# A change to a kernel

A Trainium2 kernel in raw Bass. Each change is traced through the code before it is run; then its result is given, and at the end why.

## The inputs

From the reference program:

~~~python
kernel_name = 'mk_gps_d2_gnn_r16_dc8b11'
~~~

The reference program's inputs, by name, type and shape:

~~~text
x: float32 [6250, 256]
src: int32 [106250]
dst: int32 [106250]
edge_attr_4: float32 [106250, 4]
edge_attr_8: float32 [106250, 8]
node_vec1: float32 [6250, 1]
L0_gnn_W: float32 [256, 256]
L0_gnn_att_src: float32 [4, 64]
L0_gnn_att_dst: float32 [4, 64]
L0_gnn_bias: float32 [256]
L0_mix_w_qkv: float32 [256, 768]
L0_mix_b_qkv: float32 [768]
L0_mix_kln_g: float32 [32]
L0_mix_kln_b: float32 [32]
L0_mix_vln_g: float32 [32]
L0_mix_vln_b: float32 [32]
L0_mix_w1: float32 [256, 256]
L0_mix_b1: float32 [256]
L0_mix_w2: float32 [256, 256]
L0_mix_b2: float32 [256]
L0_ffn_Wr: float32 [256, 8]
L0_ffn_br: float32 [8]
L0_ffn_W1: float32 [8, 256, 512]
L0_ffn_b1: float32 [8, 512]
L0_ffn_W2: float32 [8, 512, 256]
L0_ffn_b2: float32 [8, 256]
L0_ffn_gamma: float32 [256]
L0_ffn_beta: float32 [256]
L1_gnn_sc_w0: float32 [64, 64]
L1_gnn_sc_w1: float32 [64, 64]
L1_gnn_lin1_w0: float32 [64, 64]
L1_gnn_lin1_w1: float32 [64, 64]
L1_gnn_fc_w1: float32 [8, 64]
L1_gnn_fc_w2: float32 [64, 256]
L1_gnn_lin2_w00: float32 [64, 64]
L1_gnn_lin2_w01: float32 [64, 64]
L1_gnn_lin2_w10: float32 [64, 64]
L1_gnn_lin2_w11: float32 [64, 64]
L1_mix_Wqkv: float32 [1536, 256]
L1_mix_Wout: float32 [256, 512]
L1_mix_bout: float32 [256]
L1_ffn_attention_mask: float32 [8, 1, 1, 256]
L1_ffn_wr: float32 [256, 1]
L1_ffn_br: float32 [1]
L1_ffn_w1: float32 [256, 1024]
L1_ffn_b1: float32 [1024]
L1_ffn_w2: float32 [1024, 256]
L1_ffn_b2: float32 [256]
~~~

## The kernel

This version passes the check below. Parts that the changes do not touch are left out, as marked.

~~~python
from contextlib import ExitStack, contextmanager
import concourse.bass as bass
from concourse import mybir
F32 = mybir.dt.float32
I32 = mybir.dt.int32
BF16 = mybir.dt.bfloat16
U32 = mybir.dt.uint32
U16 = mybir.dt.uint16
ALU = mybir.AluOpType
ACT = mybir.ActivationFunctionType
AX = mybir.AxisListType
N = 6250
C = 256
R = 125
TILES = N // R
CH = 2 * R
CHUNKS = N // CH
E = 106250
P = 128
# ... lines 20 to 29 left out
NB = 2
# ... lines 31 to 52 left out
def sweep(eng, n, body, m=2, ahead=1):
    for u in range(m):
        body(u, u % m, u, u)
    blocks = (n - ahead - m) // m
    with eng.Fori(1, blocks + 1) as k:
        for r in range(m):
            body(k * m + r, r, m, m * blocks + m - 1)
    for u in range(m + m * blocks, n):
        body(u, u % m, u, u)
# ... lines 62 to 88 left out
def hold(eng, sem, value):
    eng.wait_ge(sem, value)
    eng.nop(nofuse=True)
# ... lines 92 to 104 left out
        last = nc.vector.tensor_scalar(xn[:, t, :], x[:, t, :], rn[:, t, 0:1], rn[:, t, 1:2], ALU.mult, ALU.add)
    return last
def front0(env, acc, den, iota, adst_all):
    nc, a, sem, ident, ones, stats = (env[k] for k in ("nc", "a", "sem", "ident", "ones", "stats"))
# ... lines 109 to 111 left out
    with ExitStack() as ctx:
        sb = lambda n, s, d=F32: ctx.enter_context(nc.sbuf_tensor("f0_" + n, s, d))
        pb = lambda n, s: ctx.enter_context(nc.psum_tensor("f0_" + n, s, F32))
# ... lines 115 to 132 left out
        pT, pH, pX = pb("pT", [128, 2, 512]), pb("pH", [128, 2, 512]), pb("pX", [P, NB, 512])
# ... lines 134 to 138 left out
        s_var, s_rstd, s_rn, s_xn, s_T, s_xnT, s_h, s_hrow = (
            sem("f0_" + n) for n in ("var", "rstd", "scales", "xn", "transposed", "xnT", "h", "hrow"))
        s_sx = [sem(f"f0_store_xnT{i}") for i in range(4)]
        s_st = [sem(f"f0_store_tab{i}") for i in range(4)]
        with nc.Block() as block:
# ... lines 144 to 156 left out
                def step(u, s, lo, hi):
                    if lo >= 4:
                        sp.wait_ge(s_xn, u - 3)
                    load(u, s)
                    if lo == 3:
                        edges(0, "dst", s_dst)
                        sp.dma_start(tailM[:, :], a["dst"][FULL * GE:E].rearrange("(o e) -> o e", o=1)).then_inc(s_dst, 16)
                    if lo == 5:
                        edges(1, "src", s_src)
                    if lo >= 5:
                        store(u - 5, (s - 5) % 4)
# ... lines 168 to 183 left out
                def step(u, s, lo, hi):
                    hold(pool, s_var, u + 1)
                    nc.gpsimd.tensor_tensor(out=rn[:, s % 2, :, 0], in0=ve[:, s % 2, :], in1=mhalf[:, :], op=ALU.pow)\
                      .then_inc(s_rstd, 1)
                    if hi < 12 or lo == CHUNKS - 1:
                        n = min(lo, 12)
                        end = NPAD if n == 12 else n * ZC + ZC
                        nc.gpsimd.memset(acc[:, :, n * ZC:end], 0.0)
                        nc.gpsimd.memset(den[:, n * ZC:end], 0.0)
# ... lines 193 to 270 left out
            def _(act):
# ... lines 272 to 299 left out
                def rows(u, s, lo):
                    if lo >= 4:
                        hold(act, s_st[s], (u // 4) * 32)
                    for t in range(2):
                        hold(act, s_h, 2 * u + t + 1)
                        nc.scalar.copy(hrow[:, s, t, :], pH[0:R, t, 0:C + 8])
                        nc.scalar.copy(adst_all[:, bass.ds(2 * u + t, 1), :], pH[0:R, t:t + 1, C:C + 8]).then_inc(s_hrow, 1)
                def step(u, s, lo, hi):
                    normalize(u, s, lo)
                    if lo >= 1:
                        turn(u - 1, (s - 1) % 4, lo - 1)
                    if lo >= 2:
                        rows(u - 2, (s - 2) % 4, lo - 2)
                    if lo == 7:
                        ranges()
                    if lo == 11:
                        ranges_back()
                    if lo == CHUNKS - 1:
                        turn(u, s, lo)
                        rows(u - 1, (s - 1) % 4, lo)
                        rows(u, s, lo)
                        act.drain()
                chunks_unrolled(act, step)
            @block.tensor
            def _(pe):
                def transposes(u, s, lo):
# ... lines 326 to 332 left out
                    last.then_inc(s_T, 1)
# ... lines 334 to 352 left out
                def step(u, s, lo, hi):
                    if lo == 6:
                        indices(0)
                    if lo == 8:
                        indices(1)
                    transposes(u, s % 2, lo)
                    if lo == 1:
                        pe.wait_ge(s_wga, 1)
                    if lo >= 1:
                        products(u - 1, (s - 1) % 4, lo - 1)
                    if lo == CHUNKS - 1:
                        products(u, s, lo)
# ... lines 365 to 389 left out
def edges0(env, acc, den, pI, adst_all):
    nc, a, sem, ident, ones = (env[k] for k in ("nc", "a", "sem", "ident", "ones"))
# ... lines 392 to 395 left out
    with ExitStack() as ctx:
        sb = lambda n, s, d=F32: ctx.enter_context(nc.sbuf_tensor("e0_" + n, s, d))
        pb = lambda n, s: ctx.enter_context(nc.psum_tensor("e0_" + n, s, F32))
# ... lines 399 to 413 left out
        pT = pb("pT", [128, 1024])
        pE = pb("pE", [P, 512])
        pU = pb("pU", [128, 2, 512])
        pKV, pS = pb("pKV", [128, 512]), pb("pS", [128, 512])
# ... lines 418 to 421 left out
        s_ix, s_oh, s_T, s_ohT, s_E, s_lg, s_ed, s_p, s_ohp, s_acc, s_add = (
# ... lines 423 to 440 left out
        s_blank, s_zd, s_ew, s_kw, s_wo, s_t1, s_tc1 = (
            sem("ahead_" + n) for n in ("blank", "zeros", "weights", "key_weights", "out_weights", "turned", "copied"))
# ... lines 443 to 445 left out
        def one_pass():
            with nc.Block() as block:
                @block.gpsimd
                def _(pool):
                    def step(g, s, lo, hi, k):
                        hold(pool, s_ix, g + 1)
                        for j in range(GT):
                            nc.gpsimd.indirect_dma_start(
                                out=rows[:, s, j, :], out_offset=None, in_=env["tab0"],
                                in_offset=bass.IndirectOffsetOnAxis(ap=ix[:, s, j:j + 1], axis=0))\
                              .then_inc(s_gat[s], 16)
                    blocks(pool, step)
                @block.sync
                def _(sp):
# ... lines 460 to 478 left out
                    def fold_weights():
                        sp.dma_start(w1[:, :, :], a["L0_mix_w1"].rearrange("(k p) n -> p k n", p=128)).then_inc(s_ew, 16)
                        sp.dma_start(b1c[:, :], a["L0_mix_b1"].rearrange("(k p) -> p k", p=128)).then_inc(s_ew, 16)
                        sp.dma_start(gk[:, 0, :], a["L0_mix_kln_g"].rearrange("(o d) -> o d", o=1).broadcast_to([128, HD]))\
                          .then_inc(s_ew, 16)
                        sp.dma_start(gk[:, 1, :], a["L0_mix_kln_b"].rearrange("(o d) -> o d", o=1).broadcast_to([128, HD]))\
                          .then_inc(s_ew, 16)
                        for h in range(4):
                            for i, n in enumerate(("L0_mix_vln_g", "L0_mix_vln_b")):
                                sp.dma_start(gv[HD * h:HD * (h + 1), i:i + 1], a[n].rearrange("(d o) -> d o", o=1))\
                                  .then_inc(s_ew, 16)
                    def query_biases():
                        bq = a["L0_mix_b_qkv"].rearrange("(h s d o) -> h s d o", s=3, d=HD, o=1)
                        for h in range(8):
                            sp.dma_start(bqc[HD * (h % 4):HD * (h % 4 + 1), h // 4:h // 4 + 1], bq[h, 0]).then_inc(s_ew, 16)
                    def edge_mlp():
                        sp.wait_ge(s_zd, 16)
                        for j in range(T1):
                            sp.dma_start(env["ew1_d"][8 * j:8 * j + 8, j // 2, 64 * (j % 2):64 * (j % 2) + 64],
                                         a["L1_gnn_fc_w1"]).then_inc(s_ew, 16)
                        for r in range(2):
                            for i, b in enumerate((0, 3, 2, 1)):
                                sp.dma_start(env["ew2_d"][64 * r:64 * r + 64, 64 * i:64 * i + 64],
                                             a["L1_gnn_fc_w2"][:, 64 * b:64 * b + 64]).then_inc(s_ew, 16)
# ... lines 503 to 510 stand in the diff
                        sp.dma_start(gam[0:R, 0, :], row_bc(a["L0_ffn_gamma"], R)).then_inc(s_ew, 16)
                        sp.dma_start(gam[0:R, 1, :], row_bc(a["L0_ffn_beta"], R)).then_inc(s_ew, 16)
                    def ahead(lo, hi):
# ... lines 514 to 524 left out
                        if lo == GROUPS - 1:
                            for i in range(2):
                                sp.wait_ge(s_td1[i], 48)
                            sp.wait_ge(s_ew, 16 * (12 + 8 + T1 + 8 + 7))
                    def step(g, s, lo, hi, k):
                        if lo == 0:
                            tables()
                        base = sp.value_load(baseI[0:1, bass.ds(g, 1)], min_val=0, max_val=N)
                        if lo >= SLOTS:
                            sp.wait_ge(s_E, g - SLOTS + 1)
                        sp.dma_start(dw[:, s, :], env["dst_tab"][bass.ds(base, W), :]).then_inc(s_dw[s], 16)
                        ahead(lo, hi)
                        if k is not None and s == 0:
                            sp.wait_ge(s_kv, 2 * k)
                            sp.dma_start(xk[:, :, :], env["xnT_d"][0][:, :, bass.ds((k - 1) * CH, CH)]).then_inc(s_xk, 16)
                    blocks(sp, step)
                @block.scalar
                def _(act):
                    def stage(g, s, lo):
                        if lo >= SLOTS:
                            hold(act, s_acc, g - SLOTS + 1)
                        nc.scalar.copy(ix[:, s, :], srcI[:, bass.ds(g * GT, GT)]).then_inc(s_ix, 1)
                    def turn(g, s, lo):
                        if lo >= 2:
                            hold(act, s_E, g - 1)
                        hold(act, s_T, g + 1)
                        nc.scalar.copy(ohT[:, s % 2, :, :],
                                       pT[0:W, 0:P * GT].rearrange("p (j e) -> p j e", e=P))\
# ... lines 553 to 742 left out
                def _(pe):
                    def turn(g, s, lo):
# ... lines 745 to 749 left out
                        last.then_inc(s_T, 1)
# ... lines 751 to 759 left out
                    def sums(g, s, lo):
# ... lines 761 to 763 left out
                        for j in range(GT):
                            for k in range(2):
                                nc.tensor.matmul(pU[:, s % 2, 2 * W * k:2 * W * (k + 1)], rows[:, s, j, 128 * k:128 * k + 128],
                                                 ohp[:, s % 3, j, 2 * k:2 * k + 2, :], start=j + k == 0, stop=j == GT - 1,
                                                 skip_group_check=True)
# ... lines 769 to 805 left out
                    def step(g, s, lo, hi, k):
                        if lo == 0:
                            nc.tensor.matmul(pS[:, 0:260], env["zeros"][0:1, :],
                                             env["zeros"][0:1, 0:65].unsqueeze(1).broadcast_to([1, 4, 65]), start=True,
                                             stop=False, skip_group_check=True).then_inc(s_kv, 1)
                            nc.tensor.matmul(pKV[:, :], env["zeros"][0:1, :],
                                             env["zeros"][0:1, :].unsqueeze(1).broadcast_to([1, 4, 128]), start=True,
                                             stop=True).then_inc(s_kv, 1)
                            pe.wait_ge(s_am, 1)
                            nc.tensor.transpose(pE[0:8, 0:R], amax[:, :], ident[0:R, 0:R]).then_inc(s_amT, 1)
                            turn(0, 0, 0)
                            pe.wait_ge(s_am1, 1)
                            nc.tensor.transpose(pE[0:1, 128:136], am1[:, :], ident[0:8, 0:8]).then_inc(s_amr, 1)
# ... lines 819 to 861 left out
        with nc.Block() as block:
# ... lines 863 to 872 left out
            def _(pe):
                pe.wait_ge(s_f["wq"], 1)
                for g in range(2):
                    for k in range(2):
                        last = nc.tensor.transpose(pQ[:, g, 128 * k:128 * k + 128],
                                                   wq[:, k, 128 * g:128 * g + 128], ident[:, :])
                last.then_inc(s_f["qt"], 1)
                pe.wait_ge(s_f["kd"], 1)
                for g in range(2):
                    last = nc.tensor.matmul(pD[:, 128 * g:128 * g + 128], ones[:, :], kdiag[:, g, :], start=True,
                                            stop=True, skip_group_check=True)
# ... lines 884 to 900 left out
            def _(v):
# ... lines 902 to 908 left out
                for g in range(2):
                    last = nc.vector.tensor_scalar(kdiag[:, g, :], ident[:, :], ksum[:, g:g + 1], None, ALU.mult)
# ... lines 911 to 944 left out
def row_bc(ap, parts):
    return ap.rearrange("(o n) -> o n", o=1).broadcast_to([parts, ap.shape[0]])
def back0(env, acc, den):
    nc, a, sem, ident, ones, stats = (env[k] for k in ("nc", "a", "sem", "ident", "ones", "stats"))
# ... lines 949 to 951 left out
    with ExitStack() as ctx:
        sb = lambda n, s, d=F32: ctx.enter_context(nc.sbuf_tensor("b0_" + n, s, d))
        pb = lambda n, s: ctx.enter_context(nc.psum_tensor("b0_" + n, s, F32))
        w2, crow = env["b0_w2"], env["b0_crow"]
# ... lines 956 to 968 left out
        xn1 = sb("xn1", [R, 2, 2, C])
        bn, mv, ve, rn, mhalf = (sb("bn", [R, 2, 6]), sb("mv", [R, 2, 2, 2]), sb("ve", [R, 2]), sb("rn", [R, 2, 2, 2]),
                                 sb("mhalf", [R, 2]))
# ... lines 972 to 978 stand in the diff
        s_sx = [sem("b0_storeT0"), sem("b0_storeT1")]
        s_us, s_U, s_H, s_g, s_O, s_x1, s_var, s_rstd, s_rn, s_xn1, s_T, s_xT, s_dn, s_rd, s_sum, s_sc, s_xx = (
            sem("b0_" + n) for n in ("sums", "U", "H", "gelu", "O", "x1", "var", "rstd", "scales", "xn1", "T", "xT", "den",
                                     "read", "xsum", "xscale", "xx"))
        with nc.Block() as block:
            @block.sync
            def _(sp):
# ... lines 986 to 989 left out
                def store(u, s):
                    sp.wait_ge(s_x1, u + 1)
                    rows_dma(sp, x1_v[u], x1[:, s, :, :], s_st[s])
                    sp.wait_ge(s_xT, u + 1)
                    sp.dma_start(env["xnT_d"][1][:, :, bass.ds(u * CH, CH)], xT[:, s, :, :]).then_inc(s_sx[s], 16)
                def step(u, s, lo, hi):
                    if lo >= 2:
                        sp.wait_ge(s_xx, u - 1)
                        sp.wait_ge(s_rd, u - 1)
                        sp.wait_ge(s_H, u - 1)
                    load(u, s % 2)
                    if lo >= 3:
                        store(u - 3, (s + 1) % 2)
                sweep(sp, CHUNKS, step, 4)
# ... lines 1004 to 1010 left out
            def _(act):
                def pick(u, s, lo):
                    if lo >= 2:
                        hold(act, s_U, u - 1)
                    nc.scalar.copy(us[:, s, :, :], acc[:, :, bass.ds(u * CH, CH)])
                    nc.scalar.copy(ds_[:, s, :], den[:, bass.ds(u * CH, CH)]).then_inc(s_us, 1)
                def inputs(u, s, lo):
# ... lines 1018 to 1020 left out
                    hold(act, s_sc, u + 1)
                    for t in range(2):
                        last = nc.scalar.activation(xx[:, s, t, :], xt[:, s, t, :], ACT.Identity,
                                                    bias=sc[:, s, t, 1:2], scale=sc[:, s, t, 0:1])
# ... lines 1025 to 1031 stand in the diff
                                                    bias=rn[:, s, t, 1:2], scale=rn[:, s, t, 0:1])
                    last.then_inc(s_xn1, 1)
# ... lines 1034 to 1041 stand in the diff
                        inputs(0, 0, 0)
                    if hi <= CHUNKS - 2:
                        pick(u + 1, 1 - s, lo + 1)
                    if lo >= 1:
# ... lines 1046 to 1053 left out
                        inputs(u + 1, 1 - s, lo + 1)
                    if lo >= 1:
                        turn(u - 1, 1 - s, lo - 1)
                    if lo == CHUNKS - 1:
                        normalize(u, s, lo)
                        turn(u, s, lo)
                sweep(act, CHUNKS, step)
            @block.gpsimd
            def _(pool):
                nc.gpsimd.memset(mhalf[:, :], -0.5)
                pool.drain()
                def step(u, s, lo, hi):
                    hold(pool, s_var, u + 1)
                    nc.gpsimd.tensor_tensor(out=rn[:, s, :, 0], in0=ve[:, :], in1=mhalf[:, :], op=ALU.pow)\
                      .then_inc(s_rstd, 1)
                sweep(pool, CHUNKS, step)
            @block.vector
            def _(v):
                def scales(u, s, lo):
# ... lines 1073 to 1078 stand in the diff
                                                   in1=rn[:, s, :, 0], op0=ALU.mult, op1=ALU.mult).then_inc(s_rn, 1)
                    v.drain()
                    nc.vector.tensor_copy(stats[:, bass.ds(u * 2, 2), :], rn[:, s, :, :])
                def step(u, s, lo, hi):
# ... lines 1083 to 1092 stand in the diff
                    v.wait_ge(s_U, u + 1)
                    nc.vector.tensor_tensor(out=dn[:, :, :], in0=pN[:, 0:2 * H0].rearrange("p (t h) -> p t h", t=2),
                                            in1=pself[:, bass.ds(u * 2, 2), :], op=ALU.add).then_inc(s_dn, 1)
# ... lines 1096 to 1116 left out
                        v.wait_ge(s_xn1, u - 1)
                        v.wait_ge(s_st[s], (u // 2) * 32)
                    nc.vector.tensor_tensor(out=x1[:, s, :, :], in0=yb[:, :, :],
# ... lines 1120 to 1129 stand in the diff
            def _(pe):
                def front(u, s, lo):
                    pe.wait_ge(s_us, u + 1)
                    if lo >= 2:
                        pe.wait_ge(s_rd, u - 1)
                    for t in range(2):
                        for k in range(2):
                            nc.tensor.transpose(pU[:, s, t * C + 128 * k:t * C + 128 * k + 128],
                                                us[:, s, k, t * R:t * R + R], ident[:, :])
                    if lo >= 1:
                        hold(pe, s_dn, u)
                    for t in range(2):
                        last = nc.tensor.transpose(pN[:, t * H0:t * H0 + H0], ds_[:, s, t * R:t * R + R],
                                                   ident[0:H0, 0:H0])
# ... lines 1144 to 1152 left out
                def turn(u, s, lo):
                    pe.wait_ge(s_xn1, u + 1)
                    if lo >= 1:
                        pe.wait_ge(s_xT, u)
                    for k in range(2):
                        for t in range(2):
# ... lines 1159 to 1176 stand in the diff
                        for f in range(2):
                            last = nc.tensor.matmul(pO[:, s, t * C:(t + 1) * C], gT[:, f, t * R:t * R + R], w2[:, f, :],
                                                    start=False, stop=t == 1 and f == 1, skip_group_check=True)
                    last.then_inc(s_O, 1)
                    if hi <= CHUNKS - 2:
                        front(u + 1, 1 - s, lo + 1)
                    if lo >= 1:
# ... lines 1184 to 1191 stand in the diff
    cv = env["chunk_view"]
    x1_v, x2_v = cv(env["x_d"][0]), cv(env["x_d"][1])
    NF = 2 * F0 // 128
    with ExitStack() as ctx:
        sb = lambda n, s, d=F32: ctx.enter_context(nc.sbuf_tensor("m_" + n, s, d))
        pb = lambda n, s: ctx.enter_context(nc.psum_tensor("m_" + n, s, F32))
# ... lines 1198 to 1217 left out
        xT = sb("xT", [128, 2, 2, CH])
        pH, pO, pT = pb("pH", [128, NF // 2, 512]), pb("pO", [R, 512]), pb("pT", [128, 512])
# ... lines 1220 to 1235 left out
        pX = pb("pX", [P, NB, 512])
# ... lines 1237 to 1248 left out
        s_H, s_g, s_O, s_Or, s_x2, s_var, s_rstd, s_xn2, s_T, s_xT = (
            sem("m_" + n) for n in ("H", "gelu", "O", "Oread", "x2", "var", "rstd", "xn2", "T", "xT"))
        with nc.Block() as block:
            @block.sync
            def _(sp):
# ... lines 1254 to 1300 left out
                def store(u, s):
                    sp.wait_ge(s_x2, u + 1)
                    rows_dma(sp, x2_v[u], xo[:, s, :, :], s_st[s])
                    sp.wait_ge(s_xT, u + 1)
                    sp.dma_start(env["xnT_d"][2][:, :, bass.ds(u * CH, CH)], xT[:, s, :, :]).then_inc(s_sx[s], 16)
                def step(u, s, lo, hi):
                    if lo >= 4:
                        sp.wait_ge(s_x2, u - 3)
                    load(u, s)
                    if lo == 0:
                        edges(0, "dst", s_dst)
                        edges(1, "src", s_src)
                        sp.dma_start(attr_raw[:, :], a["node_vec1"].rearrange("(t p) o -> t (p o)", p=R)).then_inc(s_lin, 16)
                        diagonal(lin, "L1_gnn_lin1_w0", "L1_gnn_lin1_w1", s_lin)
                        sp.dma_start(bout[:, :], row_bc(a["L1_mix_bout"], R)).then_inc(s_lin, 16)
                        experts()
                        ranges()
                    if lo == 1:
                        ranges_back()
                    if lo == 3:
                        later_weights()
                    if lo >= 3:
                        store(u - 3, (s + 1) % 2)
                    if lo >= 4:
                        store_rows(u - 4, s % 2)
# ... lines 1326 to 1336 left out
            def _(act):
# ... lines 1338 to 1348 left out
                def turn(u, s, lo):
# ... lines 1350 to 1353 left out
                    nc.scalar.copy(xT[:, s, :, :], pT[:, 0:2 * CH].rearrange("p (k n) -> p k n", k=2)).then_inc(s_xT, 1)
                def step(u, s, lo, hi):
                    if lo >= 2:
                        hold(act, s_O, u - 1)
                    for f in range(NF):
                        if f % 2 == 0:
                            hold(act, s_H, NF // 2 * u + f // 2 + 1)
                        x = nc.scalar.activation(hT[:, s % 2, f, :], pH[:, f // 2, (f % 2) * CH:(f % 2 + 1) * CH], ACT.Gelu,
                                                 bias=b1[:, f:f + 1])
                        if f % 2:
                            x.then_inc(s_g, 1)
                    if lo >= 2:
                        turn(u - 2, s % 2, lo - 2)
                    if lo >= 3:
                        rows(u - 3, (s + 1) % 2, lo - 3)
                    if lo == CHUNKS - 1:
                        turn(u - 1, (s + 1) % 2, lo)
                        rows(u - 2, s % 2, lo)
                        turn(u, s % 2, lo)
                        rows(u - 1, (s + 1) % 2, lo)
                        rows(u, s % 2, lo)
# ... lines 1375 to 1394 left out
            def _(v):
# ... lines 1396 to 1400 left out
                def softmax(src, dst, n, w, m):
                    nc.vector.tensor_reduce(sm[:, m:m + 1], lg[:, src, 0:w], AX.X, ALU.max)
                    v.drain()
                    ts(lg[:, dst, 0:w], lg[:, src, 0:w], sm[:, m:m + 1], None, ALU.subtract).then_inc(s_l2, 1)
# ... lines 1405 to 1485 left out
                def step(u, q, lo, hi):
# ... lines 1487 to 1525 left out
                    if lo >= 2:
                        v.wait_ge(s_T, u - 1)
# ... lines 1528 to 1541 left out
            def _(pe):
                for k in range(2):
                    last = nc.tensor.matmul(pO[0:1, 0:E8], env["x1sum"][:, k:k + 1], wr[:, k, :], start=k == 0, stop=k == 1)
                last.then_inc(s_l, 1)
                pe.wait_ge(s_wb, 1)
                nc.tensor.matmul(pT[:, 0:2], ones[0:1, :], sm[0:1, 6:8], start=True, stop=True).then_inc(s_l, 1)
# ... lines 1548 to 1584 left out
                def turn(u, s, lo):
                    pe.wait_ge(s_xn2, u + 1)
                    if lo >= 1:
                        pe.wait_ge(s_xT, u)
# ... lines 1589 to 1592 left out
                    last.then_inc(s_T, 1)
                def rows(u, s, lo):
                    pe.wait_ge(s_xT, u + 1)
# ... lines 1596 to 1605 left out
                def step(u, s, lo, hi):
                    if lo == 0:
                        hidden(0, 0, 0)
                    if lo == 1:
                        indices(1)
                    if hi <= CHUNKS - 2:
                        hidden(u + 1, (s + 1) % 4, lo + 1)
                    if lo == 0:
                        pe.wait_ge(s_ws, 1)
                    output(u, s, lo)
                    if lo >= 1:
                        turn(u - 1, (s + 1) % 2, lo - 1)
                    if lo >= 2:
                        rows(u - 2, s % 2, lo - 2)
                    if lo == CHUNKS - 1:
                        turn(u, s % 2, lo)
                        rows(u - 1, (s + 1) % 2, lo)
                        rows(u, s % 2, lo)
                sweep(pe, CHUNKS, step, 4)
def edges1(env, z):
    nc, a, sem, ident = (env[k] for k in ("nc", "a", "sem", "ident"))
    srcI, baseI = env["srcI"], env["baseI"]
    PAIRS = T1 // 2
    QW = SUB * W1
    HID = 512
    with ExitStack() as ctx:
        sb = lambda n, s, d=F32: ctx.enter_context(nc.sbuf_tensor("e1_" + n, s, d))
        pb = lambda n, s: ctx.enter_context(nc.psum_tensor("e1_" + n, s, F32))
# ... lines 1634 to 1650 left out
        pT = pH[0:8 * T1, P * PAIRS:P * (PAIRS + 1)]
# ... lines 1652 to 1660 left out
        s_ix, s_T, s_esT, s_F, s_h, s_W, s_msg, s_eq, s_oh, s_acc, s_us, s_flip, s_add = (
            sem("e1_" + n) for n in ("ix", "T", "esT", "F", "silu", "W", "msg", "equal", "oh", "acc", "copied", "flip",
                                     "added"))
        s_wk, s_xk, s_kv, s_read, s_ab, s_sd, s_ri, s_vs, s_gram, s_cp = (
            sem("k1_" + n) for n in ("weights", "x", "products", "read", "squares", "deviations", "scales", "scaled",
# ... lines 1666 to 1682 left out
        def one_pass():
            with nc.Block() as block:
                @block.gpsimd
                def _(pool):
                    def step(g, r, lo, hi, c):
                        hold(pool, s_ix, g + 1)
                        for j in range(T1):
                            nc.gpsimd.indirect_dma_start(
                                out=rows[:, r % PER, j, :], out_offset=None, in_=env["tab1"],
                                in_offset=bass.IndirectOffsetOnAxis(ap=ix[:, r % PER, j:j + 1], axis=0))\
                              .then_inc(s_gat[r % PER], 16)
                    turns(pool, step)
                @block.sync
                def _(sp):
                    def chunk(c):
                        sp.dma_start(xk[:, :, :], env["xnT_d"][2][:, :, bass.ds(c * CH, CH)]).then_inc(s_xk, 16)
                    def step(g, r, lo, hi, c):
                        s = r % PER
                        if lo >= PER:
                            sp.wait_ge(s_T, g - PER + 1)
# ... lines 1703 to 1723 left out
                def _(act):
                    def stage(g, s, lo):
                        if lo >= PER:
                            hold(act, s_msg, PAIRS * (g - PER + 1))
                        nc.scalar.copy(ix[:, s, :], srcI[:, bass.ds(g * T1, T1)]).then_inc(s_ix, 1)
                    def attributes(g, s, lo):
# ... lines 1730 to 1732 left out
                        nc.scalar.copy(esT[:, s % 2, :], pT).then_inc(s_esT, 1)
# ... lines 1734 to 1877 left out
                def _(pe):
# ... lines 1879 to 1884 left out
                    def first(g, r):
# ... lines 1886 to 1936 left out
                    def gram(c, t):
                        pe.wait_ge(s_vs, 2 * c + t + 1)
                        for d in range(4):
                            last = nc.tensor.matmul(pS[:, 128 * d:128 * d + 128], vc[0:R, t, 128 * d:128 * d + 128],
                                                    kc[0:R, t, 128 * d:128 * d + 128], start=False, stop=False,
                                                    skip_group_check=True)
# ... lines 1943 to 1962 left out
                    def step(g, r, lo, hi, c):
                        q = r % PER
                        if lo == 0:
                            nc.tensor.matmul(pS[:, :], env["zeros"][0:1, :],
                                             env["zeros"][0:1, :].unsqueeze(1).broadcast_to([1, 4, 128]), start=True, stop=False,
                                             skip_group_check=True)
# ... lines 1969 to 1999 left out
def back1(env, z):
    nc, a, sem, ident, stats, attr = (env[k] for k in ("nc", "a", "sem", "ident", "stats", "attr"))
# ... lines 2002 to 2004 left out
    with ExitStack() as ctx:
        sb = lambda n, s, d=F32: ctx.enter_context(nc.sbuf_tensor("b1_" + n, s, d))
        pb = lambda n, s: ctx.enter_context(nc.psum_tensor("b1_" + n, s, F32))
# ... lines 2008 to 2024 left out
        with nc.Block() as block:
# ... lines 2026 to 2034 left out
                def step(u, r, lo, hi):
                    if lo >= 3:
                        sp.wait_ge(s_x3, u - 2)
                        sp.wait_ge(s_A, u - 2)
                    load(u, r % 3)
                    if lo >= 3:
                        store(u - 3, (r + 1) % 2)
# ... lines 2042 to 2050 left out
                def step(u, s, lo, hi):
                    hold(pool, s_var, u + 1)
                    nc.gpsimd.tensor_tensor(out=rn[:, s, 0, :], in0=ve[:, :], in1=mhalf[:, :], op=ALU.pow)\
                      .then_inc(s_rstd, 1)
                sweep(pool, CHUNKS, step)
            @block.scalar
            def _(act):
                def pick(u, s, lo):
                    if lo >= 2:
                        hold(act, s_A, u - 1)
                    nc.scalar.copy(zs[:, s, :, :], z[:, :, bass.ds(u * CH, CH)]).then_inc(s_zs, 1)
# ... lines 2062 to 2085 left out
                def step(u, r, lo, hi):
                    s = r % 2
                    if lo == 0:
                        pick(0, 0, 0)
                    if hi <= CHUNKS - 2:
                        pick(u + 1, 1 - s, lo + 1)
                    gated(u, s, lo)
                    if lo >= 1:
                        normalize(u - 1, 1 - s, lo - 1)
                    if lo == CHUNKS - 1:
                        normalize(u, s, lo)
# ... lines 2097 to 2131 left out
            def _(pe):
                def products(u, r, lo):
# ... lines 2134 to 2150 left out
                    for t in range(2):
                        tt = slice(t * R, t * R + R)
                        for b in range(4):
                            last = nc.tensor.matmul(pA[:, s, t * C + 64 * b:t * C + 64 * b + 64], zs[:, s, b, tt],
                                                    lin2[:, min(b, 1), :], start=False, stop=t == 1 and b == 3,
                                                    skip_group_check=True)
                    last.then_inc(s_A, 1)
                def step(u, r, lo, hi):
                    products(u, r, lo)
                sweep(pe, CHUNKS, step, 6)
def ffn1(env):
    nc, a, sem, ident, ones, wsel = (env[k] for k in ("nc", "a", "sem", "ident", "ones", "wsel"))
    NF = F1 // 128
# ... lines 2164 to 2169 left out
    with ExitStack() as ctx:
        sb = lambda n, s, d=F32: ctx.enter_context(nc.sbuf_tensor("o_" + n, s, d))
        pb = lambda n, s: ctx.enter_context(nc.psum_tensor("o_" + n, s, F32))
# ... lines 2173 to 2176 left out
        before = sb("before", [R, R])
# ... lines 2178 to 2188 left out
        last_ = sb("last", [R, 1 + TILES])
# ... lines 2190 to 2193 left out
        cpart, crest = sb("cpart", [R, 3, TILES], BF16), sb("crest", [R, 2, TILES])
# ... lines 2195 to 2212 left out
        pH, pO, pS = pb("pH", [128, NF // 2, 512]), pb("pO", [R, 2, 512]), pb("pS", [R, 512])
        pT = pb("pT", [128, 512])
# ... lines 2215 to 2217 left out
        s_ix, s_T, s_xT, s_H, s_g, s_O, s_y, s_o = (
            sem("o_" + n) for n in ("ix", "T", "xT", "H", "gelu", "O", "y", "out"))
# ... lines 2220 to 2340 left out
        with nc.Block() as block:
            @block.sync
            def _(sp):
# ... lines 2344 to 2346 left out
                sp.dma_start(b2[:, :], row_bc(a["L1_ffn_b2"], R)).then_inc(s_w, 16)
# ... lines 2348 to 2361 left out
            def _(pe):
                for n in range(ROUNDS):
                    pe.wait_ge(s_cnt, n + 1)
                    nc.tensor.matmul(pS[:, 0:LADDER], ones[0:R, 0:R], cnt[:, :], start=True, stop=True).then_inc(s_tot, 1)
# ... lines 2366 to 2382 left out
        with nc.Block() as block:
# ... lines 2384 to 2397 left out
                def step(u, s, lo, hi):
                    gather(u, s, lo)
                    if lo >= 3:
                        scatter(u - 3, (s + 1) % 4, lo - 3)
# ... lines 2402 to 2407 left out
            def _(act):
                def inputs(u, s, lo):
# ... lines 2410 to 2413 left out
                    nc.scalar.copy(xnT[:, s % 2, :, 0:n],
                                   pT[:, 0:2 * CH].rearrange("p (k n) -> p k n", k=2)[:, :, 0:n]).then_inc(s_xT, 1)
# ... lines 2416 to 2422 left out
                def step(u, s, lo, hi):
                    if lo == 0:
                        inputs(0, 0, 0)
                    for f in range(NF):
                        if f % 2 == 0:
                            hold(act, s_H, NF // 2 * u + f // 2 + 1)
                        n = R * tiles(lo)
                        x = nc.scalar.activation(hT[:, s % 2, f, 0:n], pH[:, f // 2, (f % 2) * CH:(f % 2) * CH + n],
                                                 ACT.Gelu_apprx_tanh, bias=b1[:, f:f + 1])
                        if f % 2:
                            x.then_inc(s_g, 1)
                    if hi <= UNITS - 2:
                        inputs(u + 1, (s + 1) % 4, lo + 1)
                    if lo >= 1:
                        copied(u - 1, (s - 1) % 4, lo - 1)
                    if lo == UNITS - 1:
                        copied(u, s, lo)
                sweep(act, UNITS, step, 4)
            @block.tensor
            def _(pe):
                def turn(u, s, lo):
                    if lo >= 1:
                        pe.wait_ge(s_xT, u)
# ... lines 2446 to 2450 left out
                    last.then_inc(s_T, 1)
                def hidden(u, s, lo):
                    pe.wait_ge(s_xT, u + 1)
# ... lines 2454 to 2463 left out
                def step(u, s, lo, hi):
                    if lo == 0:
                        turn(0, 0, 0)
                        turn(1, 1, 1)
                        hidden(0, 0, 0)
                    if hi <= UNITS - 2:
                        hidden(u + 1, (s + 1) % 4, lo + 1)
                    if lo >= 2:
                        pe.wait_ge(s_y, u - 1)
                    for t in range(tiles(lo)):
                        for f in range(NF):
                            if t == 0 and f % 2 == 0:
                                pe.wait_ge(s_g, NF // 2 * u + f // 2 + 1)
                            last = nc.tensor.matmul(pO[:, s % 2, t * C:(t + 1) * C], hT[:, s % 2, f, t * R:t * R + R],
                                                    w2[:, f, :], start=f == 0, stop=f == NF - 1)
                        if t == 0 and hi <= UNITS - 3:
                            turn(u + 2, (s + 2) % 4, lo + 2)
                    last.then_inc(s_O, 1)
                sweep(pe, UNITS, step, 4, 2)
            @block.vector
            def _(v):
# ... lines 2485 to 2489 left out
                def step(u, s, lo, hi):
                    if lo == 0:
                        for i in range(4):
                            stage(i, i, i)
                    n = tiles(lo)
                    y = yo[:, s, 0:n, :]
                    v.wait_ge(s_y, u + 1)
                    nc.vector.tensor_tensor(out=y, in0=y, in1=b2[:, :].unsqueeze(1).broadcast_to([R, n, C]), op=ALU.add)
                    v.drain()
                    nc.vector.tensor_tensor(out=y, in0=y, in1=cw[:, 0, bass.ds(u * 2, n)].unsqueeze(2)
                                            .broadcast_to([R, n, C]), op=ALU.mult)
                    v.drain()
                    if lo >= 2:
                        v.wait_ge(s_sc[s % 2], (u // 2) * 32)
                    v.wait_ge(s_gat[s], (u // 4) * 64 + 32 * n)
                    nc.vector.tensor_tensor(out=ot[:, s % 2, 0:n, :], in0=y, in1=yg[:, s, 0:n, :], op=ALU.add)\
                      .then_inc(s_o, 1)
                    if lo >= 1 and hi <= UNITS - 4:
                        stage(u + 3, (s + 3) % 4, lo + 3)
                sweep(v, UNITS, step, 4, 3)
# ... lines 2510 to 2516 left out
def phase(env):
    nc, used = env["nc"], []
    with ExitStack() as ctx:
        def sem(name):
            used.append(ctx.enter_context(nc.semaphore(name)))
# ... lines 2522 to 2529 left out
def gps_kernel(nc, a, out):
# ... lines 2531 to 2534 left out
    with nc.allow_non_contiguous_dma(reason="bias columns and rows of a strided weight"), ExitStack() as ctx:
        sb = lambda n, s, d=F32: ctx.enter_context(nc.sbuf_tensor(n, s, d))
        env = dict(
# ... lines 2538 to 2547 left out
            ident=sb("ident", [128, 128]), ones=sb("ones", [128, 128]), zeros=sb("zeros", [1, 128]),
# ... lines 2549 to 2553 left out
            x1sum=sb("x1sum", [128, 2]), wsel=sb("wsel", [R, TILES]),
# ... lines 2555 to 2558 left out
        env["s_rows"] = [ctx.enter_context(nc.semaphore(f"edge_rows{i}")) for i in range(SLOTS)]
        ident, ones, zeros = env["ident"], env["ones"], env["zeros"]
        with phase(env):
            s_zero = env["sem"]("const_zeroed")
            with nc.Block() as block:
                @block.gpsimd
                def _(pool):
                    nc.gpsimd.memset(ident[:, :], 0.0).then_inc(s_zero, 1)
                    nc.gpsimd.memset(ones[:, :], 1.0)
                    nc.gpsimd.memset(zeros[:, :], 0.0)
                    pool.wait_ge(s_zero, 1)
                    nc.gpsimd.affine_select(out=ident[:, :], in_=ident[:, :], compare_op=ALU.not_equal, fill=1.0,
                                            base=0, pattern=[[-1, 128]], channel_multiplier=1)
                    pool.drain()
        with ExitStack() as first:
# ... lines 2574 to 2580 stand in the diff
                edges0(env, acc, den, pI, adst_all)
            with phase(env):
                back0(env, acc, den)
        with ExitStack() as second:
            z = second.enter_context(nc.sbuf_tensor("sum1", [128, 4, NPAD], F32))
            for name, shape in (("b1_sc", [128, 2, 128]), ("b1_lin2", [128, 2, 64]), ("b1_br", [R, 1]),
                                ("e1_w1", [8 * T1, T1 // 2, 128]), ("e1_w2", [128, C])):
                env[name] = second.enter_context(nc.sbuf_tensor(name, shape, F32))
# ... lines 2589 to 2614 left out
~~~

## The check

Each version is built for the chip and then run in the instruction-level simulator with its race detector on. The run must end, and the outputs must be finite and agree with the reference within bounds. A version can fail by a data race, a semaphore race, a deadlock, NaN or inf, wrong values, a read of memory that it has not written, or a refusal by the build. The simulator fills memory that was never written with NaN and refuses most reads of bytes that still belong to an earlier tile. The race detector takes semaphore waits and drains, with what follows from them, as order. Queue order serves between TensorE's matmuls and transposes, except in the row-tile case below; on another engine it does not order a compute instruction's write after an earlier compute instruction's read, whatever the distance. It also counts as data races, when nothing orders them, two engines on one PSUM bank and 32-partition quadrant, reads included; two matmuls from different row tiles of one tiling mode into one bank and quadrant; and two Pool instructions in which different Q7 cores both read or both write the same 16 partitions, the cores being counted from each operand's start partition. A wait on an engine's compute instruction covers its earlier compute instructions. Most reads of SBUF or PSUM bytes last written under another tensor's name are refused, padding included.

## Change 1, to the kernel above

~~~diff
--- before.py
+++ after.py
@@ -503,8 +503,8 @@
                     def next_stages():
                         w2, crow = env["b0_w2"], env["b0_crow"]
                         sp.dma_start(w2[:, :, :], a["L0_mix_w2"].rearrange("(k p) n -> p k n", p=128)).then_inc(s_ew, 16)
-                        sp.dma_start(crow[:, 2, :], row_bc(a["L0_gnn_bias"], 1)).then_inc(s_ew, 16)
-                        sp.dma_start(crow[:, 3, :], row_bc(a["L0_mix_b2"], 1)).then_inc(s_ew, 16)
+                        sp.dma_start(crow[:, 2, :], row_bc(a["L0_gnn_bias"], 3)).then_inc(s_ew, 16)
+                        sp.dma_start(crow[:, 3, :], row_bc(a["L0_mix_b2"], 3)).then_inc(s_ew, 16)
                         wr, br, gam = env["m_wr"], env["m_br"], env["m_gam"]
                         sp.dma_start(wr[:, :, :], a["L0_ffn_Wr"].rearrange("(k p) n -> p k n", p=128)).then_inc(s_ew, 16)
                         sp.dma_start(br[:, :], row_bc(a["L0_ffn_br"], 1)).then_inc(s_ew, 16)
@@ -972,7 +972,8 @@
         xT = sb("xT", [128, 2, 2, CH])
         pU, pN, pH, pO, pT = (pb("pU", [R, 2, 512]), pb("pN", [R, 512]), pb("pH", [128, 512]), pb("pO", [R, 2, 512]),
                               pb("pT", [128, 512]))
-        pSum = pb("pSum", [128, 512])
+        cpart, crow3, ones3 = sb("cpart", [3, 3, C], BF16), sb("crow3", [3, 2, C], BF16), sb("ones3", [3, R], BF16)
+        xsum = sb("xsum", [128, 2, 2])
         s_z = sem("b0_consts")
         s_ld = [sem("b0_load0"), sem("b0_load1")]
         s_st = [sem("b0_store0"), sem("b0_store1")]
@@ -1025,7 +1026,7 @@
                     last.then_inc(s_xx, 1)
                 def normalize(u, s, lo):
                     if lo >= 2:
-                        hold(act, s_sum, u - 1)
+                        hold(act, s_T, u - 1)
                     hold(act, s_rn, u + 1)
                     for t in range(2):
                         last = nc.scalar.activation(xn1[:, s, t, :], x1[:, s, t, :], ACT.Identity,
@@ -1034,8 +1035,12 @@
                 def turn(u, s, lo):
                     if lo >= 2:
                         hold(act, s_sx[s], (u // 2) * 16)
+                        hold(act, s_sum, u - 1)
                     hold(act, s_T, u + 1)
-                    nc.scalar.copy(xT[:, s, :, :], pT[:, 0:2 * CH].rearrange("p (k n) -> p k n", k=2)).then_inc(s_xT, 1)
+                    for k in range(2):
+                        last = nc.scalar.activation(xT[:, s, k, :], pT[:, k * CH:k * CH + CH], ACT.Copy,
+                                                    accum_out=xsum[:, s, k:k + 1])
+                    last.then_inc(s_xT, 1)
                 def step(u, s, lo, hi):
                     if lo == 0:
                         pick(0, 0, 0)
@@ -1073,6 +1078,10 @@
                     if lo >= 2:
                         v.wait_ge(s_xx, u - 1)
                     nc.vector.tensor_copy(sc[:, s, :, :], sc_all[:, bass.ds(u * 2, 2), :]).then_inc(s_sc, 1)
+                def summed(u, s):
+                    v.wait_ge(s_xT, u + 1)
+                    nc.vector.tensor_tensor(out=env["x1sum"][:, :], in0=env["x1sum"][:, :], in1=xsum[:, s, :], op=ALU.add)\
+                      .then_inc(s_sum, 1)
                 def finish(u, s):
                     v.wait_ge(s_rstd, u + 1)
                     nc.vector.scalar_tensor_tensor(out=rn[:, s, :, 1], in0=mv[:, s, :, 0], scalar=-1.0,
@@ -1083,10 +1092,27 @@
                     if lo == 0:
                         nc.vector.tensor_scalar(sc_all[:, :, 0], stats[:, :, 0], 1.0, None, ALU.add)
                         nc.vector.tensor_copy(sc_all[:, :, 1], stats[:, :, 1])
+                        scales(0, 0, 0)
+                        nc.vector.tensor_copy(ones3[:, :], ones[0:3, 0:R])
+                        nc.vector.memset(env["x1sum"][:, :], 0.0)
+                        nc.vector.tensor_tensor(out=crow[:, 0, :], in0=crow[:, 2, :], in1=crow[:, 3, :], op=ALU.add)
+                        v.drain()
+                        for i in range(3):
+                            nc.vector.tensor_copy(cpart[:, i, :], crow[:, i, :])
+                            v.drain()
+                            if i < 2:
+                                nc.vector.tensor_tensor(out=crow[:, i + 1, :], in0=crow[:, i, :], in1=cpart[:, i, :],
+                                                        op=ALU.subtract)
+                                v.drain()
+                        nc.vector.tensor_scalar(crow[:, 3, :], cpart[:, 0, :], ident[0:3, 0:1], None, ALU.mult)
+                        v.drain()
+                        nc.vector.scalar_tensor_tensor(out=crow[:, 0, :], in0=cpart[:, 1, :], scalar=ident[0:3, 1:2],
+                                                       in1=crow[:, 3, :], op0=ALU.mult, op1=ALU.add)
+                        v.drain()
                         for t in range(2):
-                            nc.vector.tensor_tensor(out=crow[:, t, :], in0=crow[:, 2, :], in1=crow[:, 3, :], op=ALU.add)
+                            nc.vector.scalar_tensor_tensor(out=crow3[:, t, :], in0=cpart[:, 2, :], scalar=ident[0:3, 2:3],
+                                                           in1=crow[:, 0, :], op0=ALU.mult, op1=ALU.add)
                         v.drain().then_inc(s_z, 1)
-                        scales(0, 0, 0)
                     if hi <= CHUNKS - 2:
                         scales(u + 1, 1 - s, lo + 1)
                     v.wait_ge(s_ld[s], (u // 2 + 1) * 80)
@@ -1120,10 +1146,14 @@
                                             in1=pO[:, s, :].rearrange("p (t c) -> p t c", t=2), op=ALU.add)
                     v.drain().then_inc(s_x1, 1)
                     ln_stats(nc, v, x1[:, s, :, :], bn, mv[:, s, :, :], ve, s_var)
+                    if lo >= 2:
+                        summed(u - 2, s)
                     if lo == CHUNKS - 1:
                         finish(u, s)
-                        v.wait_ge(s_sum, CHUNKS)
-                        nc.vector.tensor_copy(env["x1sum"][:, :], pSum[:, 0:2])
+                        v.drain()
+                        summed(u - 1, 1 - s)
+                        v.drain()
+                        summed(u, s)
                         v.drain()
                 sweep(v, CHUNKS, step)
             @block.tensor
@@ -1159,18 +1189,13 @@
                             last = nc.tensor.transpose(pT[:, k * CH + t * R:k * CH + t * R + R],
                                                        xn1[:, s, t, 128 * k:128 * k + 128], ident[0:R, 0:R])
                     last.then_inc(s_T, 1)
-                    for k in range(2):
-                        for t in range(2):
-                            last = nc.tensor.matmul(pSum[:, k:k + 1], xn1[:, s, t, 128 * k:128 * k + 128], ones[0:R, 0:1],
-                                                    start=False, stop=False, skip_group_check=True)
-                    last.then_inc(s_sum, 1)
                 def step(u, s, lo, hi):
                     if lo == 0:
                         front(0, 0, 0)
                         pe.wait_ge(s_z, 1)
                     if lo >= 2:
                         pe.wait_ge(s_x1, u - 1)
-                    nc.tensor.matmul(pO[:, s, :], ones[0:1, 0:R], crow[:, 0:2, :].rearrange("o t c -> o (t c)"), start=True,
+                    nc.tensor.matmul(pO[:, s, :], ones3[:, :], crow3[:, :, :].rearrange("o t c -> o (t c)"), start=True,
                                      stop=False, skip_group_check=True)
                     pe.wait_ge(s_g, u + 1)
                     for t in range(2):
@@ -1184,8 +1209,6 @@
                         turn(u - 1, 1 - s, lo - 1)
                     if lo == CHUNKS - 1:
                         turn(u, s, lo)
-                nc.tensor.matmul(pSum[:, 0:2], env["zeros"][0:1, 0:128], env["zeros"][0:1, 0:2], start=True, stop=False,
-                                 skip_group_check=True)
                 sweep(pe, CHUNKS, step)
 def ffn0(env, z):
     nc, a, sem, ident, ones, stats = (env[k] for k in ("nc", "a", "sem", "ident", "ones", "stats"))
@@ -2574,7 +2597,7 @@
             acc = first.enter_context(nc.sbuf_tensor("sum0", [128, 2, NPAD], F32))
             den = first.enter_context(nc.sbuf_tensor("den0", [H0, NPAD], F32))
             env["b0_w2"] = first.enter_context(nc.sbuf_tensor("b0_w2", [128, 2, C], F32))
-            env["b0_crow"] = first.enter_context(nc.sbuf_tensor("b0_crow", [1, 4, C], F32))
+            env["b0_crow"] = first.enter_context(nc.sbuf_tensor("b0_crow", [3, 4, C], F32))
             with phase(env), nc.psum_tensor("window0", [P, 512], F32) as pI, \
                     nc.sbuf_tensor("dst_logits", [R, TILES, 8], F32) as adst_all:
                 front0(env, acc, den, pI[:, 0:W], adst_all)
~~~

### Trace

1. The hunks in diff order.
 - Sync, edges0: the two `crow` loads broadcast to 3 partitions. The number of `s_ew` increments is unchanged.
 - back0 allocation: `pSum` (one PSUM bank) goes. SBUF gains `cpart` [3,3,C] BF16, `crow3` [3,2,C] BF16, `ones3` [3,R] BF16 and `xsum` [128,2,2] F32.
 - ACT `normalize`: the hold moves from `s_sum` to `s_T`.
 - ACT `turn`: a hold on `s_sum` is added. One copy becomes two activations with `accum_out=xsum[:, s, k:k + 1]`.
 - Vector: `summed` is new and adds `xsum` into `x1sum`.
 - Vector step, `lo == 0`: `scales(0, 0, 0)` moves up, directly behind the writes of `sc_all`. A three-way BF16 split of the constant row is added.
 - Vector step end: `summed(u - 2, s)`, and two more calls in the last trip.
 - PE: the `pSum` matmuls and their increment go. The opening matmul of `pO` takes `ones3` and `crow3`.
 - `b0_crow` grows to 3 partitions.

2. Loads. `crow[:, 2, :]` now covers partitions 0 to 2, and `row_bc(..., 3)` gives [3, 256]. The shapes match. There are still two increments of 16, so `sp.wait_ge(s_ew, 16 * (12 + 8 + T1 + 8 + 7))` still counts the same DMAs. That wait sits at `lo == GROUPS - 1` in the earlier block, so `crow` is written before back0 reads it.

3. Space. Per partition the additions are 1536 + 1024 + 250 + 16 bytes, under 3 KiB. `b0_crow` [1,4,C] and [3,4,C] both take 4096 bytes per partition. The growth is small, and the total cannot be formed from the printed lines. PSUM loses a bank.

4. Does `normalize` still protect `xn1[:, s]`? Its readers were PE's transposes and the sum matmuls. The matmuls are gone, and ACT's hold on `s_T` in its own turn(u-2), issued before normalize(u), covers the transposes of chunk u-2. For u=2, `s_T >= 1` means turn(0) has completed. The slot is free.

5. Semaphore chain over 25 chunks. ACT turn(u) with `lo >= 2` holds `s_sum >= u - 1`, that is, summed(0..u-2) done. Vector issues summed(u-2) in its step u.
 - Middle, u=10: Vector's step 10 runs summed(8), which needs `s_xT >= 9`. ACT turn(8) runs in ACT step 9, where the loop calls it with `lo - 1` = 1, so it has no hold on `s_sum` there. No cycle.
 - Last: Vector step 24 runs summed(22), finish(24), then summed(23), which needs `s_xT >= 24` from turn(23) in ACT step 24. turn(23) needs `s_sum >= 22`, met since summed(21) in step 23.
 - turn(24) needs `s_sum >= 23`, given by summed(22), and `s_T >= 25`, which rests on `s_xn1 >= 25`. That rests on `s_rn` from finish(24), issued before summed(23). The chain ends.

6. Is `xsum[:, s]` safe between ACT and Vector? Writes of chunk u come after summed(u-2), in the loop by the hold on `s_sc` in `inputs`, and reads after `s_xT >= u + 1`. The increment rides on the second activation, and a wait on it covers the first. Both directions are ordered. ACT reading PSUM and writing F32 to SBUF is legal.

7. `x1sum` accumulation. The memset is in step 0 and the first `summed` in step 2, with drains between them. Consecutive `summed` calls in steps u and u+1 are separated by `v.drain().then_inc(s_x1, 1)`. In the last trip a `v.drain()` stands before and between the extra calls. This closes.

8. The constant row. After `crow0 = crow2 + crow3` a drain follows. For i=0, `cpart0` is rounded from `crow0`, drain, `crow1 = crow0 - cpart0`, drain. For i=1, `cpart1`, drain, `crow2 = crow1 - cpart1`, drain. For i=2, `cpart2`, drain. Then `crow3` is the masked part 0, drain, `crow0` adds masked part 1, drain, and `crow3` tile t adds masked part 2. With `ident[0:3, p:p + 1]`, partition p keeps part p, and the K=3 product with ones restores nearly the FP32 sum. All operands start at partition 0. PE reads after `s_z`, set on the closing drain. The values are right.

9. The moved `scales(0, 0, 0)`. In order, Vector issues:
 `nc.vector.tensor_scalar(sc_all[:, :, 0], ...)`,
 `nc.vector.tensor_copy(sc_all[:, :, 1], stats[:, :, 1])`,
 then from `scales`, `nc.vector.tensor_copy(sc[:, s, :, :], sc_all[:, bass.ds(u * 2, 2), :])`.
 With u=0 the last reads `sc_all[:, 0:2, :]`, both columns, just written. Does anything order the read? The body of `scales` is wholly printed, and its only wait is under `if lo >= 2`, with lo=0 here. Before the change, `v.drain().then_inc(s_z, 1)` stood between the writes and the call. Now the first drain comes after `scales`, the `ones3` copy, the memset and the add.

10. Could Vector's queue supply that order? The Trainium skill's VectorE page says the per-op pipeline flush does not make a same-engine read-after-write safe, and that a consumer right behind its producer was measured reading stale data without a semaphore. Here the column 1 write is the immediately preceding instruction, with no operation between. ACT's `hold(act, s_sc, u + 1)` comes after the copy and cannot order its input.

11. Later calls. `scales(1, 1, 1)` comes after many drains in step 0 and is clean. The `ones3` copy and the memset touch other bytes and are drained before `s_z`. The fault is confined to the first call.

12. Weighing. Semaphore chain, buffer reuse, arithmetic and operand rules hold on the printed lines. The one fault is the undrained Vector write-then-read of `sc_all` in the first trip. It stands in program text on every schedule and is met at the very start of back0's Vector stream. The forecast is a data race report on `sc_all`.

Verdict before the run: it fails with a data race (chance of passing: 5 in 100).

### Result

The version failed with a data race.

~~~text
RaceCondition: Single-core race (core 0)
READ(b0_sc_all) without proper synchronization with prior op WRITE(b0_sc_all) which is DVE instruction #2256, but this READ is only synchronized with DVE instructions through #2255.
Prior Instruction I-5808 : DVE TensorScalarPtr out=[dt.float32@b0_sc_all_set:[[100, 125], [2, 50]]] in=[dt.float32@stats_set:[[100, 125], [2, 50]], 1] op0=AluOpType.add reverse0=False op1=AluOpType.bypass reverse1=False apply_transpose=False is_tensor_scalar_addr=False is_scalar_tensor_tensor=False is_tensor_tensor_scan=False negate_second_output=False 
Current Instruction I-5810 : DVE TensorCopy out=[dt.float32@b0_sc_set:[[8, 125], [1, 4]]] in=[dt.float32@b0_sc_all_set:[[100, 125], [1, 4]]]  update:S[b0_xscale]++1
~~~

## Trying a fix

Step 9 found this fault. Prior I-5808, DVE instruction #2256, is the column 0 `tensor_scalar` into `sc_all`; current I-5810 is the copy in `scales(0, 0, 0)`, ordered only through #2255. A drain between both `sc_all` writes and that call is missing.

~~~diff
--- before.py
+++ after.py
@@ -1093,4 +1093,5 @@
                         nc.vector.tensor_scalar(sc_all[:, :, 0], stats[:, :, 0], 1.0, None, ALU.add)
                         nc.vector.tensor_copy(sc_all[:, :, 1], stats[:, :, 1])
+                        v.drain()
                         scales(0, 0, 0)
                         nc.vector.tensor_copy(ones3[:, :], ones[0:3, 0:R])
~~~

The drain completes both column writes before `scales(0, 0, 0)` reads them, and the early call stays. It adds no semaphore count, no buffer and no wait on another engine, so no deadlock can come from it. What remains is a second fault that the early stop hid: the accumulating activations, the BF16 row split or the `x1sum` chain. Their printed waits and drains close, so the risk is modest. Chance of passing: 88 in 100.

The patched version passed the check.

The run confirms that the added drain orders both `sc_all` writes before the early call, and that no second fault was hidden behind the first; the patched version was not run on a chip. The patch cures the fault and gives up no part of the change, only any overlap across one more drain. Moving the call behind the drain that follows the `crow[:, 0, :]` add would also serve, untested, without an extra drain.

## Why change 1 failed

The deciding rule is in the check's text: order on Vector comes from waits and drains, and queue order does not serve there. In the passing kernel `v.drain().then_inc(s_z, 1)` stood between the `sc_all` writes and the call.

Harm on a chip is unclear. The Trainium skill's VectorE page says the per-op flush does not make a same-engine read-after-write safe. But its tensor copy case went stale only in the writer's last columns, and one intervening op removed the effect. The column 0 pair has such an op, and the column 1 pair reads the first 2 of 50 written elements. That case was not run.

The trace in hindsight. The forecast was right, and by the true cause. Step 9 decided it: lo=0 skips the only wait, and the first drain comes after the read. Step 10 leaves out that the page's copy measurement concerned the tail of the written tile, and that one intervening op, which the column 0 write has, removed the effect. The result settles step 3's open space total, since the build produced a program that ran. The patched version keeps the `s_sum` chain, the `xsum` reuse and the three-way constant split, so the check accepts what steps 4 to 8 say of them. Step 2's count agrees with the printed `s_ew` loads (12, 8, T1 + 8 and 7), though the calls that issue them stand in left-out lines.

To carry over. When a Vector call is moved earlier, find the drain or wait that used to order it. Check whether the call reads bytes written, or writes bytes read, by an earlier Vector instruction that no remaining drain or wait covers, counting waits guarded by `lo >= 2` as absent in the first trip.
